# A change to a kernel

A Trainium2 kernel in Tile. Each change is traced through the code before it is run; then its result is given, and at the end why.

## The inputs

The reference program's inputs, by name, type and shape:

~~~text
x: float32 [32, 256, 256]
ctx_1024: float32 [32, 256, 256]
L0_xattn_Wq: float32 [256, 256]
L0_xattn_Wk: float32 [256, 256]
L0_xattn_Wv: float32 [256, 256]
L1_xattn_norm1_w: float32 [256]
L1_xattn_norm1_b: float32 [256]
L1_xattn_norm2_w: float32 [256]
L1_xattn_norm2_b: float32 [256]
L1_xattn_norm3_w: float32 [256]
L1_xattn_norm3_b: float32 [256]
L1_xattn_gamma1: float32 [256]
L1_xattn_gamma2: float32 [256]
L1_xattn_fc1_w: float32 [4, 256]
L1_xattn_fc1_b: float32 [4]
L1_xattn_fc2_w: float32 [256, 4]
L1_xattn_fc2_b: float32 [256]
~~~

## The kernel

This version passes the check below.

~~~python
from contextlib import ExitStack
import concourse.bass as bass
import concourse.tile as tile
from concourse import mybir
from concourse._compat import with_exitstack
from concourse.masks import make_identity
F32 = mybir.dt.float32
I32 = mybir.dt.int32
AF = mybir.ActivationFunctionType
ALU = mybir.AluOpType
AX = mybir.AxisListType
PSUM = bass.MemoryType.PSUM
P = 128
D = 256
NC = D // P
NH = 16
DK = D // NH
FH = 4
EPS = 1e-5
QB = 4
SL = 32
@with_exitstack
def tile_xattn_seq(
    ctx: ExitStack,
    tc: tile.TileContext,
    x: bass.AP,
    mem: bass.AP,
    wq: bass.AP,
    wk_w: bass.AP,
    wv: bass.AP,
    n1w: bass.AP,
    n1b: bass.AP,
    n2w: bass.AP,
    n2b: bass.AP,
    n3w: bass.AP,
    n3b: bass.AP,
    g1: bass.AP,
    g2: bass.AP,
    fc1w: bass.AP,
    fc1b: bass.AP,
    fc2w: bass.AP,
    fc2b: bass.AP,
    out: bass.AP,
):
    nc = tc.nc
    B = x.shape[0]
    NQ = B // QB
    NT = B * NC
    TQ = QB * NC
    NM, NK = FH + 1, FH + 2
    ctx.enter_context(tc.manual_schedule())
    const = ctx.enter_context(tc.tile_pool(name="const", bufs=1))
    small = ctx.enter_context(tc.tile_pool(name="small", bufs=3))
    ps = ctx.enter_context(tc.tile_pool(name="ps", bufs=2, space=PSUM))
    l0_stage, l0_psum, ps1_stage = (ExitStack() for _ in range(3))
    wk = ctx.enter_context(tc.tile_pool(name="work", bufs=2, side="right"))
    ld = ctx.enter_context(tc.tile_pool(name="ld", bufs=4, side="right"))
    l0 = l0_stage.enter_context(tc.tile_pool(name="l0", bufs=1))
    ps0 = l0_psum.enter_context(tc.tile_pool(name="ps0", bufs=1, space=PSUM))
    def bank(tag, name):
        return ps.tile([P, NC, D], F32, tag=tag, name=name)
    x_all = const.tile([P, B, NC, D], F32)
    skip = x_all.rearrange("p b t d -> p (b t) d")
    cq_of = {}
    def by_tokens(src):
        return src.rearrange("b (p t) d -> p b t d", t=NC)
    def load_c(q, first=0, queue=nc.sync):
        if q not in cq_of:
            cq_of[q] = ld.tile([P, QB, NC, D], F32, tag="cq", name=f"cq_{q}")
        n = 1 if first else QB
        lo = q * QB + (1 if first == 2 else 0)
        hi = q * QB + (1 if first == 1 else QB)
        queue.dma_start(cq_of[q][:, lo - q * QB : hi - q * QB], by_tokens(mem[lo:hi]))
    def load_x(lo, hi):
        nc.sync.dma_start(x_all[:, lo:hi], by_tokens(x[lo:hi]))
    load_x(0, 1)
    load_c(0, 1)
    w_nat = {}
    for name, w in (("q", wq), ("k", wk_w), ("v", wv)):
        w_nat[name] = wk.tile([P, NC, D], F32, tag="e", name=f"w{name}_nat", bufs=4)
        nc.scalar.dma_start(w_nat[name], w.rearrange("(c p) d -> p c d", p=P))
    vec = l0.tile([4 * NC, P], F32)
    def load_vec(i, v):
        nc.sync.dma_start(vec[NC * i : NC * (i + 1), :], v.rearrange("(c p) -> c p", p=P))
    load_vec(0, n1w)
    load_c(0, 2)
    for i, v in enumerate((n1b, n2w, n2b)):
        load_vec(i + 1, v)
    fc1_nat = l0.tile([FH, D], F32)
    nc.sync.dma_start(fc1_nat, fc1w)
    fc2_nat = l0.tile([P, NC, FH], F32)
    nc.sync.dma_start(fc2_nat, fc2w.rearrange("(c p) h -> p c h", p=P))
    m5 = const.tile([NM, D], F32)
    nc.sync.dma_start(m5[FH:NM, :], fc2b.unsqueeze(0))
    load_c(1)
    def rows(name, v, n):
        t = (l0 if name == "w3r" else const).tile([n, D], F32, name=name)
        nc.sync.dma_start(t, v.partition_broadcast(n))
        return t
    w3r = rows("w3r", n3w, NM)
    k6 = const.tile([NK, D], F32)
    nc.sync.dma_start(k6[NM:NK, :], n3b.unsqueeze(0))
    fc1b_bc = l0.tile([P, FH], F32)
    nc.sync.dma_start(fc1b_bc, fc1b.partition_broadcast(P))
    g1r, g2r = rows("g1r", g1, NM), rows("g2r", g2, NM)
    load_c(2)
    w2_bc = const.tile([P, D], F32)
    nc.sync.dma_start(w2_bc, n2w.partition_broadcast(P))
    tail = const.tile([NM, D], F32)
    nc.gpsimd.memset(tail, 0.0)
    nc.sync.dma_start(tail[FH:NM, :], n3b.unsqueeze(0))
    bias2 = const.tile([NM, D], F32)
    nc.gpsimd.memset(bias2, 0.0)
    nc.sync.dma_start(bias2[FH:NM, :], n2b.unsqueeze(0))
    load_x(1, 2 * QB)
    load_c(3)
    for q in range(2, NQ):
        load_x(q * QB, (q + 1) * QB)
    zeros = l0.tile([P, D], F32)
    nc.vector.memset(zeros, 0.0)
    idle = bank("et", "p_idle")
    for i in range(4):
        nc.tensor.matmul(idle[:, i % NC, :], zeros[:, 0:P], zeros, start=True, stop=True)
    ident = const.tile([P, P], F32)
    make_identity(nc, ident)
    wqT = l0.tile([P, NC, D], F32)
    wkT = l0.tile([P, NC, D], F32)
    wvT = l0.tile([P, NC, D], F32)
    v1 = l0.tile([P, NC, NH, SL], F32)
    nc.gpsimd.memset(v1, 0.0)
    nc.gpsimd.memset(v1[:, :, :, DK : DK + 1], 1.0)
    ones = l0.tile([P, P], F32)
    nc.gpsimd.memset(ones, 1.0)
    qT = l0.tile([P, QB, D], F32)
    kT = l0.tile([P, QB, D], F32)
    qmT = l0.tile([P, 2, D], F32)
    m_all = l0.tile([P, 2, NC, QB, SL], F32)
    nc.gpsimd.memset(m_all, 0.0)
    row_of = l0.tile([P, SL], F32)
    nc.vector.tensor_reduce(row_of, ident.rearrange("p (h c) -> p c h", c=SL), AX.X, ALU.add)
    half_of = l0.tile([P, 2], F32)
    nc.vector.tensor_reduce(
        half_of, row_of.rearrange("p (e c) -> p e c", c=DK), AX.X, ALU.add
    )
    q_half = l0.tile([P, 2], F32)
    nc.vector.tensor_scalar_mul(q_half, half_of, DK**-0.5)
    ones_at = DK, 0
    att = const.tile([P, NC, D], F32)
    g_sl = const.tile([P, 2, NC, QB, SL], F32)
    n_all = const.tile([P, NQ, NC, QB, NM], F32)
    fc1T = const.tile([P, NC, SL], F32)
    nc.gpsimd.memset(fc1T, 0.0)
    nc.gpsimd.memset(g_sl, 0.0)
    nc.gpsimd.memset(g_sl[:, :, :, :, FH:NM], 1.0)
    def turned(src, tag, name, psum=None):
        pt = psum(f"pt_{name}") if psum else bank(tag, f"pt_{name}")
        for dc in range(NC):
            for t in range(NC):
                nc.tensor.transpose(
                    pt[:, dc, t * P : (t + 1) * P], src[:, t, dc * P : (dc + 1) * P], ident
                )
        return pt
    def statistics(st, src):
        for t in range(NC):
            nc.vector.bn_stats(st[:, t, :], src[:, t, :])
    def moments(st, n, name, eng=None):
        eng = eng or nc.gpsimd
        def t(what, c=1, bufs=2):
            return small.tile([P, n, c], F32, tag=f"{what}{n}", name=f"{what}_{name}", bufs=bufs)
        sm, df, sq, v4, ve, nm = t("sm", 2), t("df"), t("sq"), t("v4"), t("ve"), t("nmean")
        rs, nmr = t("rs", 1, 3), t("nmr", 1, 3)
        eng.tensor_sub(df, st[:, :, 1:2], st[:, :, 4:5])
        eng.tensor_add(sm, st[:, :, 1:3], st[:, :, 4:6])
        eng.tensor_mul(sq, df, df)
        eng.tensor_scalar(v4, sm[:, :, 1:2], 4.0 / D, 4 * EPS, ALU.mult, ALU.add)
        eng.tensor_add(ve, v4, sq)
        nc.gpsimd.tensor_tensor(
            rs.rearrange("p n o -> p (n o)"),
            ve.rearrange("p n o -> p (n o)"),
            neg_half[:, 0:n],
            ALU.pow,
        )
        def product():
            eng.tensor_scalar(nm, sm[:, :, 0:1], -0.5, 0.0, ALU.mult, ALU.add)
            eng.tensor_mul(nmr, nm, rs)
        if eng is nc.gpsimd:
            product()
            return rs, nmr
        return rs, nmr, product
    neg_half = const.tile([P, 2 * TQ], F32)
    nc.gpsimd.memset(neg_half, -0.5)
    st_of, mc_of, mx_of = {}, {}, {}
    def st_tile(q):
        if q not in st_of:
            st_of[q] = small.tile([P, 2, QB, NC, 6], F32, tag="st", name=f"st_{q}", bufs=5)
        return st_of[q]
    def stats_c(n):
        q, b = n // QB, n % QB
        statistics(st_tile(q - 1)[:, 0, b], cq_of[q][:, b])
    def stats_x(n):
        q, b = n // QB, n % QB
        statistics(st_tile(q)[:, 1, b], x_all[:, n])
    def flat(st):
        return st.rearrange("p b t c -> p (b t) c")
    def moments_c(q):
        rn = moments(flat(st_of[q - 1][:, 0]), TQ, f"c{q}")
        for b in range(QB):
            mc_of[q * QB + b] = *rn, b * NC
    def moments_ahead(q):
        rs, nmr, product = moments(flat(st_of[q - 1][:, 0]), TQ, f"c{q}", nc.vector)
        for b in range(QB):
            mc_of[q * QB + b] = rs, nmr, b * NC
        return product
    def moments_x(q, lo, hi):
        rn = moments(flat(st_of[q][:, 1, lo:hi]), (hi - lo) * NC, f"x{q}_{lo}")
        for b in range(lo, hi):
            mx_of[q * QB + b] = *rn, (b - lo) * NC
    def first_moments(lo, hi):
        q, a, b = lo // QB, lo % QB, (hi - 1) % QB + 1
        rs, nmr, product = moments(
            flat(st_of[q][:, 1, a:b]), (hi - lo) * NC, f"x{q}_{a}", nc.vector
        )
        def ends():
            product()
            for n in range(lo, hi):
                mx_of[n] = rs, nmr, (n - lo) * NC
                norm_x(n)
        return ends
    def moments_both(q):
        rn = moments(st_of[q].rearrange("p k b t c -> p (k b t) c"), 2 * TQ, f"b{q}")
        for b in range(QB):
            mc_of[(q + 1) * QB + b] = *rn, b * NC
            mx_of[q * QB + b] = *rn, TQ + b * NC
    def norm_c(n):
        rs, nmr, i = mc_of.pop(n)
        for t in range(NC):
            row = cq_of[n // QB][:, n % QB, t, :]
            nc.gpsimd.tensor_scalar(
                row, row, rs[:, i + t, :], nmr[:, i + t, :], ALU.mult, ALU.add
            )
    def even_normed(*ns):
        for n in ns:
            rs, nmr, i = mc_of[n]
            row = cq_of[n // QB][:, n % QB, 0, :]
            nc.gpsimd.tensor_scalar(row, row, rs[:, i, :], nmr[:, i, :], ALU.mult, ALU.add)
    def odd_normed(*ns):
        for n in ns:
            rs, nmr, i = mc_of[n]
            row = cq_of[n // QB][:, n % QB, 1, :]
            nc.scalar.activation(
                row, row, AF.Identity, bias=nmr[:, i + 1, :], scale=rs[:, i + 1, :]
            )
    def norm_x(n):
        rs, nmr, i = mx_of.pop(n)
        row = x_all[:, n, 0, :]
        nc.gpsimd.tensor_scalar(row, row, rs[:, i, :], nmr[:, i, :], ALU.mult, ALU.add)
        row = x_all[:, n, 1, :]
        nc.scalar.activation(
            row, row, AF.Identity, bias=nmr[:, i + 1, :], scale=rs[:, i + 1, :]
        )
    nxT_of, nfT_of, col_of, eT_of, e_of = {}, {}, {}, {}, {}
    def turn_c(n, copy=nc.vector.tensor_copy, psum=None):
        q, b = n // QB, n % QB
        if b == 0:
            nxT_of[q] = wk.tile([P, QB, NC, D], F32, tag="nxT", name=f"nxT_{q}", bufs=2)
        copy(nxT_of[q][:, b], turned(cq_of[q][:, b], "tp", f"c_{n}", psum))
    def by_columns(psum, name, weights, moving, copy=nc.vector.tensor_copy):
        pg = psum(f"p{name}")
        for kc in range(NC):
            for b in range(QB):
                nc.tensor.matmul(
                    pg[SL * b : SL * (b + 1), 0, :],
                    weights(kc, b),
                    moving[:, b, kc, :],
                    start=(kc == 0),
                    stop=(kc == NC - 1),
                )
        t = wk.tile([P, D], F32, tag="col", name=f"col_{name}", bufs=3)
        copy(t, pg[:, 0, :])
        return t
    def tokens_first(psum, src, name):
        pt = psum(f"pt_{name}")
        for t in range(NC):
            nc.tensor.transpose(pt[:, 0, t * P : (t + 1) * P], src[:, t * P : (t + 1) * P], ident)
        return pt[:, 0, :].rearrange("p (t b c) -> p t b c", t=NC, c=SL)
    x0T = wk.tile([P, NC, D], F32, tag="nfT", name="x0T", bufs=3)
    c0T = wk.tile([P, NC, D], F32, tag="nfT", name="c0T", bufs=3)
    nc.vector.tensor_copy(x0T, turned(x_all[:, 0], "tp", "x0"))
    nc.scalar.copy(wqT, turned(w_nat["q"], "tp", "wq"))
    nc.vector.tensor_copy(c0T, turned(cq_of[0][:, 0], "et", "c0"))
    nc.scalar.copy(wkT, turned(w_nat["k"], "et", "wk"))
    def project(what, wt, src, k):
        pp = bank("tp", f"pp_{what}{k}")
        for dc in range(NC):
            nc.tensor.matmul(
                pp[:, 0, :],
                wt[:, dc, P * k : P * (k + 1)],
                src[:, dc, :],
                start=(dc == 0),
                stop=(dc == NC - 1),
            )
        return pp[:, 0, :]
    def project_queries(k, by_scalar):
        pp = project("q", wqT, x0T, k)
        for e in range(2):
            dst = qT[:, 2 * k + e, :]
            if by_scalar:
                nc.scalar.activation(
                    dst, pp, AF.Identity, bias=zeros[:, 0:1], scale=q_half[:, e : e + 1]
                )
            else:
                nc.vector.tensor_scalar(
                    dst, pp, half_of[:, e : e + 1], DK**-0.5, ALU.mult, ALU.mult
                )
    def project_keys(k):
        pp = project("k", wkT, c0T, k)
        for e in range(2):
            at = ones_at[e]
            nc.scalar.activation(
                kT[:, 2 * k + e, :],
                pp,
                AF.Identity,
                bias=row_of[:, at : at + 1],
                scale=half_of[:, e : e + 1],
            )
    def turn_values():
        nc.scalar.copy(wvT, turned(w_nat["v"], "tp", "wv"))
    def project_values(t, copy):
        pp = bank("tp", f"pp_v{t}")
        for dc in range(NC):
            nc.tensor.matmul(
                pp[:, t, :],
                c0T[:, dc, t * P : (t + 1) * P],
                wvT[:, dc, :],
                start=(dc == 0),
                stop=(dc == NC - 1),
            )
        copy(v1[:, t, :, 0:DK], pp[:, t, :].rearrange("p (h e) -> p h e", e=DK))
    def pair_products(*pairs):
        for t in range(NC):
            for p, lhs, rhs, dst in pairs:
                for i in range(2):
                    r = SL * (p % 2 * 2 + i)
                    nc.tensor.matmul(
                        dst[i][:, t, :],
                        lhs[r : r + SL, t * P : (t + 1) * P],
                        rhs[r : r + SL, :],
                        start=True,
                        stop=True,
                    )
    head_banks = [0]
    def four_banks(name):
        at = head_banks[0]
        head_banks[0] = (at + QB) % 6
        return [
            ps0.tile([P, NC, D], F32, tag=f"h{i}", name=f"{name}_{i}")
            if i < QB
            else bank("et", f"{name}_{i}")
            for i in ((at + n) % 6 for n in range(QB))
        ]
    spare = [0]
    def free_bank(name):
        spare[0] += 1
        i = 2 + spare[0] % 2
        return ps0.tile([P, NC, D], F32, tag=f"h{i}", name=name)
    def head_of(j, i):
        return 8 * (j // 2) + 2 * i + j % 2
    def head_queries(j):
        sq = four_banks(f"sq{j}")
        qk = qT[:, j, :], kT[:, j, :]
        pair_products((0, *qk, sq[0:2]), (1, *qk, sq[2:4]))
        return sq
    def head_maxima(j, sq, heads):
        for i in heads:
            nc.vector.tensor_reduce(
                m_all[:, j % 2, :, i, ones_at[j % 2]], sq[i], AX.X, ALU.max, negate=True
            )
    def head_less(j):
        pm = bank("tp", f"pm_{j}")
        for t in range(NC):
            nc.tensor.transpose(
                pm[:, 0, t * P : (t + 1) * P],
                m_all[:, j % 2, t].rearrange("p b c -> p (b c)"),
                ident,
            )
        return lambda: nc.vector.tensor_add(qmT[:, j % 2, :], pm[:, 0, :], qT[:, j, :])
    def head_keys(j):
        sk = four_banks(f"sk{j}")
        kq = kT[:, j, :], qmT[:, j % 2, :]
        pair_products((0, *kq, sk[0:2]), (1, *kq, sk[2:4]))
        eT_of[j] = wk.tile([P, QB, NC, D], F32, tag="eTq", name=f"eT_h{j}", bufs=2)
        for i in range(QB):
            nc.scalar.activation(eT_of[j][:, i], sk[i], AF.Exp)
    def tp_bank(name):
        return bank("tp", name)
    def head_values(j, copy=nc.scalar.copy):
        col_of[j] = by_columns(
            tp_bank,
            f"h{j}",
            lambda kt, i: v1[:, kt, head_of(j, i), :],
            eT_of.pop(j),
            copy,
        )
    def head_turned(j):
        pa = tokens_first(tp_bank, col_of.pop(j), f"h{j}")
        def weighted():
            rd = small.tile([P, NC, QB, 1], F32, tag="rdh", name=f"rd_h{j}")
            nc.vector.reciprocal(rd, pa[:, :, :, DK : DK + 1])
            nc.vector.tensor_mul(
                att.rearrange("p t (k i e d) -> p t k i e d", i=QB, e=2, d=DK)[
                    :, :, j // 2, :, j % 2, :
                ],
                pa[:, :, :, 0:DK],
                rd.to_broadcast([P, NC, QB, DK]),
            )
        return weighted
    vecT = l0.tile([P, 4 * NC], F32)
    f1T = l0.tile([P, NC * FH], F32)
    wq2 = const.tile([P, NC], F32)
    bq = const.tile([P, NC], F32)
    fc1b_all = const.tile([P, FH], F32)
    b1f = l0.tile([P, NC, FH], F32)
    att_scale = D**-0.5
    w1c, b1c, w2c, b2c = (vecT[:, NC * i : NC * (i + 1)] for i in range(4))
    def setup_fc1():
        pt = bank("tp", "pt_vec")
        nc.tensor.transpose(pt[:, 0, 0 : 4 * NC], vec, ident[0 : 4 * NC, 0 : 4 * NC])
        for dc in range(NC):
            nc.tensor.transpose(
                pt[:, 1, dc * FH : (dc + 1) * FH],
                fc1_nat[:, dc * P : (dc + 1) * P],
                ident[0:FH, 0:FH],
            )
        nc.scalar.copy(vecT, pt[:, 0, 0 : 4 * NC])
        nc.scalar.copy(f1T, pt[:, 1, 0 : NC * FH])
        for dc in range(NC):
            pf = f1T[:, dc * FH : (dc + 1) * FH]
            for dst, v, factor in ((fc1T[:, dc, 0:FH], w1c, 2.0), (b1f[:, dc, :], b1c, 1.0)):
                nc.gpsimd.tensor_scalar(
                    dst, pf, v[:, dc : dc + 1], factor, ALU.mult, ALU.mult
                )
    def setup_queries():
        w1s = l0.tile([P, NC], F32)
        nc.gpsimd.tensor_scalar(w1s, w1c, 2 * att_scale, 0.0, ALU.mult, ALU.add)
        nc.gpsimd.tensor_mul(bq, b2c, w1s)
        nc.gpsimd.tensor_mul(wq2, w2c, w1s)
        nc.gpsimd.tensor_scalar(wq2, wq2, 2.0, 0.0, ALU.mult, ALU.add)
        nc.gpsimd.tensor_scalar(w2_bc, w2_bc, 2.0, 0.0, ALU.mult, ALU.add)
    def setup_bias():
        pb = bank("tp", "p_b1f")
        for dc in range(NC):
            nc.tensor.matmul(
                pb[:, 0, 0:FH], ones, b1f[:, dc, :], start=(dc == 0), stop=(dc == NC - 1)
            )
        nc.vector.tensor_add(fc1b_all, pb[:, 0, 0:FH], fc1b_bc)
    m5c = l0.tile([NM, D], F32)
    m5_sum = l0.tile([NM, 1], F32)
    m5_nmean = l0.tile([NM, 1], F32)
    def setup_m():
        pt = bank("tp", "pt_m5")
        for dc in range(NC):
            nc.tensor.transpose(pt[0:FH, 0, dc * P : (dc + 1) * P], fc2_nat[:, dc, :], ident)
        nc.scalar.copy(m5[0:FH, :], pt[0:FH, 0, :])
    def setup_rows():
        nc.vector.tensor_reduce(m5_sum, m5, AX.X, ALU.add)
        nc.gpsimd.tensor_scalar(m5_nmean, m5_sum, -1.0 / D, 0.0, ALU.mult, ALU.add)
        nc.gpsimd.tensor_scalar(m5c, m5, m5_nmean, 0.0, ALU.add, ALU.add)
        nc.gpsimd.tensor_mul(k6[0:NM, :], m5c, w3r)
    mkT = l0.tile([P, NC, NM + NK], F32)
    outer = l0.tile([P, NC, NM * NM + NK * NK], F32)
    gram_m = const.tile([P, 1, NM, NM], F32)
    gram_k = const.tile([P, 1, NK, NK], F32)
    def setup_outer():
        pt = bank("tp", "pt_mk")
        for dc in range(NC):
            for src, n, at in ((m5c, NM, 0), (k6, NK, NM)):
                nc.tensor.transpose(
                    pt[:, dc, at : at + n], src[:, dc * P : (dc + 1) * P], ident[0:n, 0:n]
                )
        nc.vector.tensor_copy(mkT, pt[:, :, 0 : NM + NK])
        for dc in range(NC):
            for n, at, to in ((NM, 0, 0), (NK, NM, NM * NM)):
                v = mkT[:, dc, at : at + n]
                nc.gpsimd.tensor_mul(
                    outer[:, dc, to : to + n * n].rearrange("p (i j) -> p i j", j=n),
                    v.unsqueeze(2).to_broadcast([P, n, n]),
                    v.unsqueeze(1).to_broadcast([P, n, n]),
                )
    def setup_gram():
        pg = free_bank("p_gram")
        for dc in range(NC):
            nc.tensor.matmul(
                pg[:, 0, 0 : NM * NM + NK * NK],
                ones,
                outer[:, dc, :],
                start=(dc == 0),
                stop=(dc == NC - 1),
            )
        nc.vector.tensor_scalar_mul(
            gram_m.rearrange("p o i j -> p (o i j)"), pg[:, 0, 0 : NM * NM], 1.0 / D
        )
        nc.vector.tensor_scalar_mul(
            gram_k.rearrange("p o i j -> p (o i j)"),
            pg[:, 0, NM * NM : NM * NM + NK * NK],
            att_scale,
        )
    w_out = const.tile([P, D], F32)
    nc.gpsimd.memset(w_out, 0.0)
    def output_gammas():
        nc.vector.tensor_mul(g1r, g1r, g2r)
        nc.vector.tensor_mul(g2r, g2r, m5)
    def output_bias():
        nc.vector.tensor_mul(tail, tail, g1r)
        nc.vector.tensor_add(g2r, g2r, tail)
    def output_rows():
        nc.vector.tensor_add(g2r, g2r, bias2)
        nc.vector.tensor_mul(g1r, g1r, k6[0:NM, :])
        for j in range(QB):
            nc.sync.dma_start(w_out[SL * j : SL * j + NM, :], g2r)
            nc.sync.dma_start(w_out[SL * j + NM : SL * j + 2 * NM, :], g1r)
    on_scalar = nc.scalar.copy
    by_vector = nc.vector.tensor_copy
    def stats(*ns):
        for n in ns:
            stats_c(n)
    project_queries(0, False)
    project_keys(0)
    turn_values()
    stats(0, 1)
    sq = head_queries(0)
    head_maxima(0, sq, range(QB))
    setup_m()
    project_keys(1)
    project_queries(1, True)
    setup_rows()
    sq = head_queries(1)
    less = head_less(0)
    head_maxima(1, sq, (0,))
    less()
    head_maxima(1, sq, (1, 2, 3))
    setup_fc1()
    project_values(0, on_scalar)
    head_keys(0)
    setup_queries()
    stats(2)
    head_less(1)()
    setup_outer()
    stats(3)
    project_values(1, by_vector)
    moments_c(0)
    even_normed(0, 1, 2, 3)
    sq = head_queries(2)
    stats(4)
    head_maxima(2, sq, (0, 1))
    head_values(0)
    setup_bias()
    head_maxima(2, sq, (2, 3))
    head_keys(1)
    odd_normed(0, 1)
    weighted = head_turned(0)
    stats(5)
    head_less(2)()
    weighted()
    sq = head_queries(3)
    stats(6)
    head_maxima(3, sq, range(QB))
    head_values(1)
    odd_normed(2, 3)
    head_keys(2)
    weighted = head_turned(1)
    stats(7)
    moments_c(1)
    even_normed(4, 5, 6, 7)
    head_less(3)()
    weighted()
    setup_gram()
    head_keys(3)
    stats(8, 9)
    head_values(2, by_vector)
    turn_c(0, by_vector, free_bank)
    turn_c(1, by_vector, free_bank)
    weighted = head_turned(2)
    stats(10)
    weighted()
    odd_normed(4, 5)
    head_values(3)
    turn_c(2, on_scalar, free_bank)
    odd_normed(6, 7)
    stats(11)
    c_ends = moments_ahead(2)
    head_turned(3)()
    turn_c(3, on_scalar, free_bank)
    load_c(4)
    turn_c(4, on_scalar)
    turn_c(5, on_scalar)
    l0_psum.close()
    ps1 = ps1_stage.enter_context(
        tc.tile_pool(name="ps1", bufs=2, space=PSUM, reuse_waits="tile")
    )
    def sm_bank(name):
        return ps1.tile([P, NC, D], F32, tag="sm", name=name)
    def add_attention(lo, hi):
        nc.gpsimd.dma_start(
            x_all[:, lo:hi],
            att.unsqueeze(1).to_broadcast([P, hi - lo, NC, D]),
            accum_op=ALU.add,
        )
    def turn_x(n):
        px = turned(x_all[:, n], "tp", f"x_{n}")
        nfT_of[n] = wk.tile([P, NC, D], F32, tag="nfT", name=f"nfT_{n}", bufs=3)
        for dc in range(NC):
            nc.scalar.activation(
                nfT_of[n][:, dc, :],
                px[:, dc, :],
                AF.Identity,
                bias=bq[:, dc : dc + 1],
                scale=wq2[:, dc : dc + 1],
            )
    def scale_skip(n):
        nc.gpsimd.tensor_mul(
            x_all[:, n], x_all[:, n], w2_bc.unsqueeze(1).to_broadcast([P, NC, D])
        )
    def cross_scores(n):
        nxT, nfT = nxT_of[n // QB][:, n % QB], nfT_of.pop(n)
        sc = ps1.tile([P, NC, D], F32, tag="s", name=f"sc_{n}")
        for qt in range(NC):
            for dc in range(NC):
                nc.tensor.matmul(
                    sc[:, qt, :],
                    nfT[:, dc, qt * P : (qt + 1) * P],
                    nxT[:, dc, :],
                    start=(dc == 0),
                    stop=(dc == NC - 1),
                )
        def softmax():
            nm = small.tile([P, NC], F32, tag="nm", name=f"nm_{n}")
            nc.vector.tensor_reduce(nm, sc, AX.X, ALU.max, negate=True)
            e = wk.tile([P, NC, D], F32, tag="e", name=f"e_{n}", bufs=4)
            for qt in range(NC):
                nc.scalar.activation(e[:, qt, :], sc[:, qt, :], AF.Exp, bias=nm[:, qt : qt + 1])
            e_of[n] = e
        return softmax
    def cross_turned(n):
        q, b = n // QB, n % QB
        if b == 0:
            eT_of[q] = wk.tile([P, QB, NC, D], F32, tag="eTq", name=f"eTq_{q}", bufs=2)
        nc.scalar.copy(eT_of[q][:, b], turned(e_of.pop(n), "et", f"e_{n}"))
    def values(q):
        col_of[q] = by_columns(
            sm_bank,
            f"f{q}",
            lambda kc, b: fc1T[:, kc, :],
            nxT_of[q],
            nc.scalar.copy if q < 2 else nc.vector.tensor_copy,
        )
    def values_turned(q):
        g = tokens_first(sm_bank, col_of.pop(q), f"f{q}")
        nc.vector.tensor_copy(g_sl[:, q % 2, :, :, 0:FH], g[:, :, :, 0:FH])
    def cross_values(q):
        col_of[q] = by_columns(
            sm_bank if q < NQ - 1 else tp_bank, f"v{q}", lambda kc, b: g_sl[:, q % 2, kc, b, :], eT_of.pop(q)
        )
    def cross_weighted(q):
        g = tokens_first(sm_bank if q < NQ - 1 else tp_bank, col_of.pop(q), f"v{q}")
        nc.vector.tensor_copy(n_all[:, q], g[:, :, :, 0:NM])
    def add_first(n):
        nc.vector.tensor_add(x_all[:, n], x_all[:, n], att)
        stats_x(n)
    add_attention(QB, 2 * QB)
    add_first(0)
    ends = first_moments(0, 1)
    turn_c(6, by_vector)
    values(0)
    turn_c(7, on_scalar)
    c_ends()
    load_c(5)
    add_first(1)
    ends()
    values_turned(0)
    values(1)
    turn_x(0)
    odd_normed(8, 9)
    ends = first_moments(1, 2)
    add_attention(2 * QB, 3 * QB)
    add_first(2)
    ends()
    values_turned(1)
    even_normed(8, 9)
    ends = first_moments(2, 3)
    l0_stage.close()
    late = ctx.enter_context(tc.tile_pool(name="late", bufs=1, reuse_waits="tile"))
    v_sl = late.tile([P, NQ, NC, QB, SL], F32)
    u_sl = late.tile([P, NQ, NC, QB, SL], F32)
    t_sl = late.tile([P, NQ, NC, QB, SL], F32)
    HQ = NQ // 2
    zeroed = [
        *((sl[:, k * HQ : (k + 1) * HQ], 0.0) for sl in (v_sl, u_sl, t_sl) for k in range(2)),
        (v_sl[:, :, :, :, FH:NM], 1.0),
        (u_sl[:, :, :, :, NM : NK + 1], 1.0),
    ]
    scaled_at = [25, 26, 26, 27, 27, 28, 29, 29, 31, 31, 32, 32, 32, 32]
    def first_step(s, between=()):
        q, b = s // QB, s % QB
        if b == 0 and 2 <= q and q + 4 < NQ:
            load_c(q + 4)
        if s in (2, 3):
            add_attention((s + 1) * QB, (s + 2) * QB)
        elif b == 0 and 0 < q < NQ - 4:
            add_attention((q + 4) * QB, (q + 5) * QB)
        late_turn = s in (27, 29, 31)
        if 0 <= s - 2 < B and not late_turn:
            cross_turned(s - 2)
        if s < QB:
            stats_c(s + 3 * QB)
        if 2 <= s < 2 * QB:
            for n in (2 * s, 2 * s + 1):
                stats_x(n)
            if s < QB:
                ends = first_moments(2 * s, 2 * s + 2)
        if QB <= s and s + 3 * QB < B:
            stats_c(s + 3 * QB)
        if s >= 2 * QB and s + 2 * QB < B:
            stats_x(s + 2 * QB)
        if b == QB - 1 and 4 <= q + 2 < NQ:
            if q + 3 < NQ:
                moments_both(q + 2)
            else:
                moments_x(q + 2, 0, QB)
        if QB < s < B - 1:
            turn_x(s + 1)
        for n in {9: (12,), 10: (13, 14), 11: (15,)}.get(s, ()):
            norm_x(n)
        if 3 * QB <= s < B - 2 * QB:
            norm_x(s + QB)
        elif B - 2 * QB < s <= B - QB:
            norm_x(s + QB - 1)
        if s + QB < B and s >= QB:
            turn_c(s + QB)
        for n in {7: (13,), 8: (14, 15), 9: (16, 17), 10: (18,)}.get(s, ()):
            norm_c(n)
        if 2 * QB + 2 < s < B - 2 * QB:
            norm_c(s + 2 * QB)
        for n, at in enumerate(scaled_at):
            if s == at:
                scale_skip(n)
        if 2 * QB <= s < 2 * QB + len(zeroed):
            nc.gpsimd.memset(*zeroed[s - 2 * QB])
        if b == 2 and 1 < q < NQ:
            values_turned(q)
        if b == 1 and 1 < q < NQ:
            values(q)
        if b == 2 and 0 < q <= NQ:
            cross_values(q - 1)
        if b == 3 and 0 < q <= NQ:
            cross_weighted(q - 1)
        for f, *args in between:
            f(*args)
        if s < B:
            softmax = cross_scores(s)
            if s <= QB:
                turn_x(s + 1)
            if s == 0:
                add_first(3)
            softmax()
        if late_turn:
            cross_turned(s - 2)
        if s in (1, 2):
            even_normed(s + 2 * QB + 1)
            odd_normed(s + 2 * QB + 1)
        if s in (2, 3):
            ends()
        elif s == QB:
            moments_x(2, 0, 2)
        elif s == QB + 1:
            norm_x(2 * QB)
            moments_x(2, 2, QB)
        elif s == QB + 2:
            norm_x(2 * QB + 1)
            moments_c(3)
            norm_x(2 * QB + 2)
            norm_c(3 * QB)
        elif s == QB + 3:
            norm_x(2 * QB + 3)
        elif s == 2 * QB:
            moments_both(3)
    n_flat = n_all.rearrange("p g t b c -> p (g t b) c")
    v_flat = v_sl.rearrange("p g t b c -> p (g t b) c")
    u_flat = u_sl.rearrange("p g t b c -> p (g t b) c")
    t_flat = t_sl.rearrange("p g t b c -> p (g t b) c")
    def hidden(lo, hi):
        ts, n = slice(lo * TQ, hi * TQ), (hi - lo) * TQ
        rd = small.tile([P, n, 1], F32, tag=f"rdf{n}", name=f"rd_f{lo}", bufs=1)
        nc.vector.reciprocal(rd, n_flat[:, ts, FH:NM])
        pre = small.tile([P, n, FH], F32, tag=f"pre{n}", name=f"pre_{lo}", bufs=1)
        nc.vector.tensor_mul(pre, n_flat[:, ts, 0:FH], rd.to_broadcast([P, n, FH]))
        pre2 = small.tile([P, n, FH], F32, tag=f"pre2{n}", name=f"pre2_{lo}", bufs=1)
        nc.vector.tensor_add(pre2, pre, fc1b_all.unsqueeze(1).to_broadcast([P, n, FH]))
        return lambda: nc.scalar.activation(v_flat[:, ts, 0:FH], pre2, AF.Gelu)
    TG = 2 * TQ
    def rows_of(k):
        ts = slice(k * TG, (k + 1) * TG)
        return v_flat[:, ts, 0:NM], u_flat[:, ts, 0:NK], t_flat[:, ts, 0:NK]
    third = {}
    def times_gram(src, gram, n, name):
        w = late.tile([P, TG, n, n], F32, tag=f"w{n}", name=f"w_{name}", bufs=1)
        nc.gpsimd.tensor_mul(
            w, src.unsqueeze(2).to_broadcast([P, TG, n, n]), gram.to_broadcast([P, TG, n, n])
        )
        return w
    def third_a(k):
        third[k] = times_gram(rows_of(k)[0], gram_m, NM, f"m{k}")
    def third_b(k):
        vg = small.tile([P, TG, NM], F32, tag="vg3", name=f"vg3_{k}", bufs=2)
        nc.vector.tensor_reduce(vg, third.pop(k), AX.X, ALU.add)
        vgv = small.tile([P, TG, NM], F32, tag="vgv3", name=f"vgv3_{k}", bufs=2)
        nc.gpsimd.tensor_mul(vgv, vg, rows_of(k)[0])
        third[k] = vgv
    def third_c(k):
        v5, u6, _ = rows_of(k)
        var = small.tile([P, TG], F32, tag="var3", name=f"var3_{k}", bufs=2)
        nc.vector.tensor_reduce(var, third.pop(k), AX.X, ALU.add)
        ve = small.tile([P, TG], F32, tag="ve3", name=f"ve3_{k}", bufs=2)
        nc.gpsimd.tensor_scalar(ve, var, 0.0, EPS, ALU.max, ALU.add)
        r3 = small.tile([P, TG, 1], F32, tag="r3", name=f"r3_{k}", bufs=2)
        nc.gpsimd.tensor_tensor(
            r3.rearrange("p t o -> p (t o)"), ve, neg_half[:, 0:TG], ALU.pow
        )
        nc.gpsimd.tensor_mul(u6[:, :, 0:NM], v5, r3.to_broadcast([P, TG, NM]))
        third[k] = times_gram(u6, gram_k, NK, f"k{k}")
    def third_d(k):
        nc.vector.tensor_reduce(rows_of(k)[2], third.pop(k), AX.X, ALU.add)
    ut_of, vt_of, pvt_of = {}, {}, {}
    def slots_first(dst, sl):
        for t in range(NC):
            nc.tensor.transpose(
                dst[:, t * P : (t + 1) * P], sl[:, t, :, :].rearrange("p b c -> p (b c)"), ident
            )
    def turn_u(g, copy=nc.scalar.copy):
        pt = bank("tp", f"pt_u{g}")
        slots_first(pt[:, 0, :], u_sl[:, g])
        slots_first(pt[:, 1, :], t_sl[:, g])
        ut_of[g] = late.tile([P, NC, D], F32, tag="ut", name=f"ut_{g}", bufs=3)
        copy(ut_of[g], pt)
    def turn(what, sl, g, copy=nc.scalar.copy):
        pt = bank("tp", f"pt_{what}{g}")
        slots_first(pt[:, 0, :], sl[:, g])
        vt_of[what, g] = late.tile([P, D], F32, tag=f"{what}t", name=f"{what}t_{g}", bufs=2)
        copy(vt_of[what, g], pt[:, 0, :])
    def turn_v(g, copy=nc.scalar.copy):
        turn("v", v_sl, g, copy)
    def turn_t(g, copy=nc.scalar.copy):
        turn("t", t_sl, g, copy)
    def by_queries(p, dst):
        ut = ut_of[p // 2]
        return p, ut[:, 1, :], ut[:, 0, :], dst
    def by_keys(p, dst):
        return p, ut_of[p // 2][:, 0, :], vt_of["t", p // 2], dst
    def to_output(p, dst):
        return p, vt_of["v", p // 2], w_out, dst
    def self_values(g):
        pvt_of[g] = by_columns(
            tp_bank, f"u{g}", lambda kt, b: u_sl[:, g, kt, b, :], eT_of.pop(NQ + g), nc.scalar.copy
        )
    def self_weighted(g):
        pvt = pvt_of.pop(g)
        pt = bank("tp", f"pt_a{g}")
        for t in range(NC):
            nc.tensor.transpose(pt[:, 0, t * P : (t + 1) * P], pvt[:, t * P : (t + 1) * P], ident)
        return pt[:, 0, :].rearrange("p (n c) -> p n c", c=SL)
    def divide(g, pa):
        rd = small.tile([P, TQ, 1], F32, tag="rd2", name=f"rd2_{g}")
        nc.vector.reciprocal(rd, pa[:, :, NM : NM + 1])
        nc.vector.tensor_mul(
            v_flat[:, g * TQ : (g + 1) * TQ, NM : 2 * NM],
            pa[:, :, 0:NM],
            rd.to_broadcast([P, TQ, NM]),
        )
    def two_banks(name):
        return [sm_bank(f"{name}_{i}") for i in range(2)]
    def early_scores(g):
        first = [bank("et", f"sc0_{2 * g}_{i}") for i in range(2)]
        second = two_banks(f"sc0_{2 * g + 1}")
        pair_products(by_queries(2 * g, first), by_queries(2 * g + 1, second))
        for b, sc in enumerate(first + second):
            nc.vector.tensor_reduce(t_sl[:, g, :, b, NK], sc, AX.X, ALU.max, negate=True)
    def early_weights(g):
        first = [bank("et", f"sc1_{2 * g}_{i}") for i in range(2)]
        second = two_banks(f"sc1_{2 * g + 1}")
        pair_products(by_keys(2 * g, first), by_keys(2 * g + 1, second))
        eT_of[NQ + g] = ld.tile([P, QB, NC, D], F32, tag="cq", name=f"eT2_{g}")
        for b, sc in enumerate(first + second):
            nc.scalar.activation(eT_of[NQ + g][:, b], sc, AF.Exp)
    gelu_of = {}
    def hide(lo, hi):
        gelu_of[lo] = hidden(lo, hi)
    def activate(lo):
        gelu_of.pop(lo)()
    between = {
        20: [(hide, 0, 4)],
        24: [(output_gammas,)],
        25: [(output_bias,)],
        27: [(output_rows,)],
        28: [(turn_t, 0, by_vector), (hide, 4, 6)],
        29: [(early_weights, 0)],
        30: [(turn_t, 1, by_vector)],
        31: [(self_values, 0)],
    }
    beside = {
        20: [(activate, 0), (third_a, 0)],
        21: [(third_b, 0), (third_a, 1)],
        22: [(third_c, 0), (third_b, 1)],
        24: [(third_d, 0), (third_c, 1)],
        25: [(turn_u, 0, by_vector)],
        26: [(turn_u, 1, by_vector), (early_scores, 0), (third_d, 1)],
        28: [(activate, 4), (third_a, 2), (early_scores, 1)],
        29: [(third_b, 2), (turn_u, 2, by_vector)],
        30: [(third_c, 2), (early_scores, 2)],
        31: [(turn_u, 3, by_vector), (third_d, 2)],
    }
    for s in range(B):
        first_step(s, between.get(s, ()))
        if s < 2:
            ends()
            if s == 0:
                ends = first_moments(3, 4)
        for f, *args in beside.get(s, ()):
            f(*args)
    ps1_stage.close()
    ps2 = ctx.enter_context(tc.tile_pool(name="ps2", bufs=1, space=PSUM, reuse_waits="tile"))
    def pair_bank(tag, name):
        t = ps2.tile([P, 2, NC, D], F32, tag=tag, name=name)
        return t, [t[:, i] for i in range(2)]
    def scores_max(p, sc):
        b = p % 2 * 2
        nc.vector.tensor_reduce(
            t_sl[:, p // 2, :, b : b + 2, NK].rearrange("p t b -> p b t"),
            sc,
            AX.X,
            ALU.max,
            negate=True,
        )
    def weights(p, sc):
        if p % 2 == 0:
            eT_of[NQ + p // 2] = ld.tile([P, QB, NC, D], F32, tag="cq", name=f"eT2_{p // 2}")
        b = p % 2 * 2
        nc.scalar.activation(eT_of[NQ + p // 2][:, b : b + 2], sc, AF.Exp)
    def out_banks(p):
        return [bank("et", f"po_{p}_{i}") for i in range(2)]
    def output(p, po):
        if isinstance(po, list):
            for i in range(2):
                n = 2 * p + i
                nc.vector.tensor_add(x_all[:, n], po[i], x_all[:, n])
        else:
            xs = x_all[:, 2 * p : 2 * p + 2]
            nc.vector.tensor_add(xs, po, xs)
        nc.sync.dma_start(by_tokens(out[2 * p : 2 * p + 2]), x_all[:, 2 * p : 2 * p + 2])
    first_step(B)
    first_step(B + 1)
    sc, banks = pair_bank("s1", "sc1_2")
    pair_products(by_keys(2, banks))
    weights(2, sc)
    first_step(B + 2)
    pa = self_weighted(0)
    divide(0, pa)
    for j in range(3, NQ):
        turn_t(j - 1)
        if j == 3:
            turn_v(0, by_vector)
        sc0, b0 = pair_bank("s0", f"sc0_{2 * j}")
        sc1, b1 = pair_bank("s1", f"sc1_{2 * j - 3}")
        pair_products(by_queries(2 * j, b0), by_keys(2 * j - 3, b1))
        scores_max(2 * j, sc0)
        if j > 3:
            turn_v(j - 3)
        weights(2 * j - 3, sc1)
        if j == 3:
            first_step(B + 3)
            hide(6, 8)
            activate(6)
            third_a(3)
        if j + 1 < NQ:
            turn_u(j + 1)
        po = out_banks(2 * j - 6)
        sc0, b0 = pair_bank("s0", f"sc0_{2 * j + 1}")
        pair_products(to_output(2 * j - 6, po), by_queries(2 * j + 1, b0))
        if j < NQ - 1:
            output(2 * j - 6, po)
            scores_max(2 * j + 1, sc0)
        else:
            scores_max(2 * j + 1, sc0)
            output(2 * j - 6, po)
        self_values(j - 2)
        if j == NQ - 1:
            break
        if j == 3:
            third_b(3)
        if j == 4:
            third_d(3)
        sc1, b1 = pair_bank("s1", f"sc1_{2 * j - 2}")
        po = out_banks(2 * j - 5)
        pair_products(by_keys(2 * j - 2, b1), to_output(2 * j - 5, po))
        weights(2 * j - 2, sc1)
        pa = self_weighted(j - 2)
        output(2 * j - 5, po)
        divide(j - 2, pa)
        if j == 3:
            third_c(3)
        done = len(scaled_at) + max(3 * (j - 3), 4 * (j - 3) - 2)
        for n in range(done, min(done + (3 if j < 5 else 4), B)):
            scale_skip(n)
    for n in range(len(scaled_at) + 14, B):
        scale_skip(n)
    g = NQ - 1
    sc1, b1 = pair_bank("s1", f"sc1_{2 * g - 2}")
    pair_products(by_keys(2 * g - 2, b1))
    weights(2 * g - 2, sc1)
    turn_t(g)
    sc0, b0 = pair_bank("s0", f"sc1_{2 * g - 1}")
    pair_products(by_keys(2 * g - 1, b0))
    pa = self_weighted(g - 2)
    weights(2 * g - 1, sc0)
    divide(g - 2, pa)
    sc1, b1 = pair_bank("s1", f"sc1_{2 * g}")
    po = out_banks(2 * g - 5)
    pair_products(by_keys(2 * g, b1), to_output(2 * g - 5, po))
    output(2 * g - 5, po)
    turn_v(g - 2)
    weights(2 * g, sc1)
    self_values(g - 1)
    sc0, b0 = pair_bank("s0", f"sc1_{2 * g + 1}")
    po = out_banks(2 * g - 4)
    pair_products(by_keys(2 * g + 1, b0), to_output(2 * g - 4, po))
    weights(2 * g + 1, sc0)
    pa = self_weighted(g - 1)
    divide(g - 1, pa)
    output(2 * g - 4, po)
    po1, b1 = pair_bank("s1", f"po_{2 * g - 3}")
    pair_products(to_output(2 * g - 3, b1))
    turn_v(g - 1)
    output(2 * g - 3, po1)
    self_values(g)
    po = out_banks(2 * g - 2)
    po1, b1 = pair_bank("s0", f"po_{2 * g - 1}")
    pair_products(to_output(2 * g - 2, po), to_output(2 * g - 1, b1))
    pa = self_weighted(g)
    divide(g, pa)
    output(2 * g - 2, po)
    turn_v(g)
    output(2 * g - 1, po1)
    po = out_banks(2 * g)
    po1, b1 = pair_bank("s1", f"po_{2 * g + 1}")
    pair_products(to_output(2 * g, po), to_output(2 * g + 1, b1))
    output(2 * g, po)
    output(2 * g + 1, po1)
_INS = [
    "x",
    "ctx_1024",
    "L0_xattn_Wq",
    "L0_xattn_Wk",
    "L0_xattn_Wv",
    "L1_xattn_norm1_w",
    "L1_xattn_norm1_b",
    "L1_xattn_norm2_w",
    "L1_xattn_norm2_b",
    "L1_xattn_norm3_w",
    "L1_xattn_norm3_b",
    "L1_xattn_gamma1",
    "L1_xattn_gamma2",
    "L1_xattn_fc1_w",
    "L1_xattn_fc1_b",
    "L1_xattn_fc2_w",
    "L1_xattn_fc2_b",
]
_OUTS = [((32, 256, 256), "float32")]
def kernel(**inputs):
    import numpy as _np
    import concourse.bacc as _bacc
    import concourse.tile as _tile
    from concourse import mybir as _mybir
    from concourse.bass_utils import run_bass_kernel_spmd as _run
    nc = _bacc.Bacc("TRN2", target_bir_lowering=False, num_devices=1)
    arrays, args = {}, []
    for name in _INS:
        a = _np.ascontiguousarray(inputs[name])
        arrays[f"in_{name}_dram"] = a
        args.append(
            nc.dram_tensor(
                f"in_{name}_dram", a.shape, _mybir.dt.from_np(a.dtype), kind="ExternalInput"
            ).ap()
        )
    for i, (shape, dtype) in enumerate(_OUTS):
        dt = _mybir.dt.from_np(_np.dtype(dtype))
        args.append(nc.dram_tensor(f"out_{i}_dram", shape, dt, kind="ExternalOutput").ap())
    with _tile.TileContext(nc) as tc:
        tile_xattn_seq(tc, *args)
    r = _run(nc, [arrays], core_ids=[0])
    got = tuple(r.results[0][f"out_{i}_dram"] for i in range(len(_OUTS)))
    return got[0]
~~~

## The check

Each version is built for the chip and then run in the instruction-level simulator with its race detector on. The run must end, and the outputs must be finite and agree with the reference within bounds. A version can fail by a data race, a semaphore race, a deadlock, NaN or inf, wrong values, a read of memory that it has not written, or a refusal by the build. The simulator fills memory that was never written with NaN and refuses most reads of bytes that still belong to an earlier tile. Tile gives a tile its slot at its first write; tiles of one tag take their slots in the order in which the code first writes them, while other ready work may be reordered; a deadlock over slots is found when the kernel is built.

## Change 1, to the kernel above

~~~diff
--- before.py
+++ after.py
@@ -114,7 +114,7 @@
     nc.sync.dma_start(bias2[FH:NM, :], n2b.unsqueeze(0))
     load_x(1, 2 * QB)
     load_c(3)
-    for q in range(2, NQ):
+    for q in range(2, NQ - 2):
         load_x(q * QB, (q + 1) * QB)
     zeros = l0.tile([P, D], F32)
     nc.vector.memset(zeros, 0.0)
@@ -263,7 +263,10 @@
         q, b = n // QB, n % QB
         if b == 0:
             nxT_of[q] = wk.tile([P, QB, NC, D], F32, tag="nxT", name=f"nxT_{q}", bufs=2)
-        copy(nxT_of[q][:, b], turned(cq_of[q][:, b], "tp", f"c_{n}", psum))
+        pt = turned(cq_of[q][:, b], "tp", f"c_{n}", psum)
+        if copy is None:
+            return lambda: nc.vector.tensor_copy(nxT_of[q][:, b], pt)
+        copy(nxT_of[q][:, b], pt)
     def by_columns(psum, name, weights, moving, copy=nc.vector.tensor_copy):
         pg = psum(f"p{name}")
         for kc in range(NC):
@@ -358,10 +361,9 @@
             else bank("et", f"{name}_{i}")
             for i in ((at + n) % 6 for n in range(QB))
         ]
-    spare = [0]
+    spare = [3, 2, 3, 0, 1, 2, 3]
     def free_bank(name):
-        spare[0] += 1
-        i = 2 + spare[0] % 2
+        i = spare.pop(0)
         return ps0.tile([P, NC, D], F32, tag=f"h{i}", name=name)
     def head_of(j, i):
         return 8 * (j // 2) + 2 * i + j % 2
@@ -477,7 +479,7 @@
                 nc.tensor.transpose(
                     pt[:, dc, at : at + n], src[:, dc * P : (dc + 1) * P], ident[0:n, 0:n]
                 )
-        nc.vector.tensor_copy(mkT, pt[:, :, 0 : NM + NK])
+        nc.scalar.copy(mkT, pt[:, :, 0 : NM + NK])
         for dc in range(NC):
             for n, at, to in ((NM, 0, 0), (NK, NM, NM * NM)):
                 v = mkT[:, dc, at : at + n]
@@ -496,13 +498,10 @@
                 start=(dc == 0),
                 stop=(dc == NC - 1),
             )
-        nc.vector.tensor_scalar_mul(
-            gram_m.rearrange("p o i j -> p (o i j)"), pg[:, 0, 0 : NM * NM], 1.0 / D
-        )
-        nc.vector.tensor_scalar_mul(
-            gram_k.rearrange("p o i j -> p (o i j)"),
-            pg[:, 0, NM * NM : NM * NM + NK * NK],
-            att_scale,
+        nm = NM * NM
+        nc.scalar.mul(gram_m.rearrange("p o i j -> p (o i j)"), pg[:, 0, 0:nm], 1.0 / D)
+        nc.scalar.mul(
+            gram_k.rearrange("p o i j -> p (o i j)"), pg[:, 0, nm : nm + NK * NK], att_scale
         )
     w_out = const.tile([P, D], F32)
     nc.gpsimd.memset(w_out, 0.0)
@@ -546,7 +545,7 @@
     head_less(1)()
     setup_outer()
     stats(3)
-    project_values(1, by_vector)
+    project_values(1, on_scalar)
     moments_c(0)
     even_normed(0, 1, 2, 3)
     sq = head_queries(2)
@@ -573,26 +572,27 @@
     even_normed(4, 5, 6, 7)
     head_less(3)()
     weighted()
-    setup_gram()
     head_keys(3)
     stats(8, 9)
-    head_values(2, by_vector)
+    head_values(2)
+    setup_gram()
+    stats(10)
     turn_c(0, by_vector, free_bank)
-    turn_c(1, by_vector, free_bank)
+    odd_normed(4)
+    head_values(3)
+    odd_normed(5)
+    stats(11)
     weighted = head_turned(2)
-    stats(10)
     weighted()
-    odd_normed(4, 5)
-    head_values(3)
+    turn_c(1, on_scalar, free_bank)
+    weighted = head_turned(3)
+    weighted()
     turn_c(2, on_scalar, free_bank)
-    odd_normed(6, 7)
-    stats(11)
-    c_ends = moments_ahead(2)
-    head_turned(3)()
     turn_c(3, on_scalar, free_bank)
     load_c(4)
-    turn_c(4, on_scalar)
-    turn_c(5, on_scalar)
+    odd_normed(6, 7)
+    turned_4 = turn_c(4, None, free_bank)
+    turn_c(5, on_scalar, free_bank)
     l0_psum.close()
     ps1 = ps1_stage.enter_context(
         tc.tile_pool(name="ps1", bufs=2, space=PSUM, reuse_waits="tile")
@@ -669,18 +669,20 @@
     add_attention(QB, 2 * QB)
     add_first(0)
     ends = first_moments(0, 1)
+    turned_4()
     turn_c(6, by_vector)
     values(0)
     turn_c(7, on_scalar)
-    c_ends()
     load_c(5)
+    ends()
+    c_ends = moments_ahead(2)
     add_first(1)
-    ends()
     values_turned(0)
     values(1)
     turn_x(0)
     odd_normed(8, 9)
     ends = first_moments(1, 2)
+    c_ends()
     add_attention(2 * QB, 3 * QB)
     add_first(2)
     ends()
@@ -703,14 +705,16 @@
         q, b = s // QB, s % QB
         if b == 0 and 2 <= q and q + 4 < NQ:
             load_c(q + 4)
-        if s in (2, 3):
-            add_attention((s + 1) * QB, (s + 2) * QB)
-        elif b == 0 and 0 < q < NQ - 4:
-            add_attention((q + 4) * QB, (q + 5) * QB)
+            if q == 2:
+                load_x((NQ - 2) * QB, B)
+        if s in (2, QB):
+            add_attention((s // 2 + 2) * QB, (s // 2 + 3) * QB)
+        elif b == 0 and 1 < q < NQ - 3:
+            add_attention((q + 3) * QB, (q + 4) * QB)
         late_turn = s in (27, 29, 31)
         if 0 <= s - 2 < B and not late_turn:
             cross_turned(s - 2)
-        if s < QB:
+        if s < 2:
             stats_c(s + 3 * QB)
         if 2 <= s < 2 * QB:
             for n in (2 * s, 2 * s + 1):
@@ -735,7 +739,7 @@
         elif B - 2 * QB < s <= B - QB:
             norm_x(s + QB - 1)
         if s + QB < B and s >= QB:
-            turn_c(s + QB)
+            turn_c(s + QB, on_scalar if s < QB + 2 else by_vector)
         for n in {7: (13,), 8: (14, 15), 9: (16, 17), 10: (18,)}.get(s, ()):
             norm_c(n)
         if 2 * QB + 2 < s < B - 2 * QB:
@@ -764,6 +768,8 @@
             softmax()
         if late_turn:
             cross_turned(s - 2)
+        if s in (2, 3):
+            stats_c(s + 3 * QB)
         if s in (1, 2):
             even_normed(s + 2 * QB + 1)
             odd_normed(s + 2 * QB + 1)
~~~

### Trace

1. Hunks in order.
- The `load_x` loop stops at group 5; x_all rows 24..31 are left for later.
- `turn_c` with `copy is None` returns a lambda holding PSUM tile `pt`.
- `free_bank` pops from `[3, 2, 3, 0, 1, 2, 3]`; tags h0..h3.
- mkT, gram_m, gram_k and the second value projection are evacuated on the scalar engine.
- The head tail is reordered: `setup_gram`, `stats`, `turn_c`, `odd_normed`; `moments_ahead(2)` is removed there; `turn_c(4, None, free_bank)` and `turn_c(5, ..., free_bank)` use ps0.
- After ps1 opens: `turned_4()`, `ends()` earlier, `moments_ahead(2)` placed here, `c_ends()` moved down.
- first_step: late `load_x`, new `add_attention` schedule, `stats_c` for 14 and 15 later, copy engine of `turn_c`.

2. Late x load. NQ = 8, so `load_x((NQ - 2) * QB, B)` at s = 8 writes rows 24..31. Does anything touch them earlier? `add_attention`: s = 2 gives (12,16), s = 4 gives (16,20), s = 8 gives (20,24), s = 12 gives (24,28), s = 16 gives (28,32). With the two early calls (4,8) and (8,12), every group from 1 up is added once, and 24..31 only after s = 8. `stats_x(s + 2 * QB)` reaches 16 at s = 8 (added at s = 4), 20 at s = 12 (added at s = 8), 24 at s = 16 (added at s = 12), 28 at s = 20 (added at s = 16). The accumulate touches rows of `x_all` that the load writes earlier in the code, so the accumulate waits on the load. On the sync queue the load follows `load_c(6)`, whose slot holds cq_2, last read by `turn_c(8..11)` at s = 4..7. Nothing circular there.

3. Bank list. The pops are setup_gram 3, turn_c 0..5 taking 2, 3, 0, 1, 2, 3: seven calls for seven entries. `four_banks` starts at 0, 4, 2, 0, 4, 2, 0, 4 for sq0, sq1, sk0, sq2, sk1, sq3, sk2, sk3; so sk3 takes et, et, h0, h1 and sk2 h0..h3. The gram's h3 follows the exponentials of sk2 written above it. turn_c(1) reuses h3 after the two `nc.scalar.mul` reads; turn_c(2) and (3) reuse h0, h1 after the sk3 exponentials; turn_c(4) reuses h2 after the vector copy of turn_c(0), and turn_c(5) h3 after turn_c(1). Each reader precedes the next writer in the code.

4. Scalar evacuations. `nc.scalar.copy(mkT, pt[...])` and `nc.scalar.mul(gram_m..., pg[...], 1.0 / D)` read PSUM on ScalarE and write fp32 SBUF, which the engine table of the Trainium skill's page "PSUM — Partial Sum Buffer" allows. Their consumers come later: `outer` directly after, the grams from s = 20. `project_values(1, on_scalar)` fills v1 before `head_values(0)`.

5. Context tiles. cq_0 is released after `turn_c(3)`, which precedes `load_c(4)`; cq_1 after `turn_c(7)`, which precedes `load_c(5)`. `odd_normed(4)`, `(5)`, `(6, 7)` all stand before turn_c(4), (5), (6), and their moments come from `moments_c(1)`, which runs `product()` at once on GpSimd. stats 8..11 each appear once: `stats(8, 9)`, `stats(10)`, `stats(11)`.

6. The deferred copy. `turned_4 = turn_c(4, None, free_bank)` leaves bank h2 unread when `l0_psum.close()` runs and ps1 takes the four banks. Can a ps1 matmul overwrite h2 first? `turned_4()` comes before `values(0)`, the first ps1 writer, and ps1 has `reuse_waits="tile"`, so a wait on the tile's accessors would include the copy if accessors are gathered at the first write. Whether a read after the pool closes is accepted, or whether the waits were taken when the pool closed, is not in the printed lines. It stays a possible fault, not a certain one. nxT_1 itself is fully written before `values(1)`: turn_c(4), (5), (6), (7) all precede it.

7. Moments of group 2. `moments_ahead(2)` calls `moments(..., nc.vector)`. On that path only df, sm, sq, v4, ve and rs are written; nmr is written in `product()` alone, by `eng.tensor_mul(nmr, nm, rs)`, and `product` is returned as `c_ends`. `mc_of[8..11] = rs, nmr, b * NC` is recorded at once, so the dictionary lookup finds the tiles either way. The question is whether `c_ends()` still precedes every reader of nmr.
- Code order now: `ends()`; `c_ends = moments_ahead(2)`; `add_first(1)`; `values_turned(0)`; `values(1)`; `turn_x(0)`; `odd_normed(8, 9)`; `ends = first_moments(1, 2)`; `c_ends()`.
- `odd_normed(8, 9)` issues `nc.scalar.activation(row, row, AF.Identity, bias=nmr[:, i + 1, :], scale=rs[:, i + 1, :])` with i = 0 for n = 8 and i = 2 for n = 9. It reads nmr columns 1 and 3.
- Before the change `c_ends()` stood above `odd_normed(8, 9)`. Now it stands below it. A dependency tracker sees a read with no earlier write, then a write after the read; it cannot turn that into the wanted order.

8. What do those bytes hold? The tag is `nmr8` (n = TQ = 8) with bufs = 3. Its tiles so far are nmr_c0 and nmr_c1; the nmr of c2 is the third tile, and first_moments uses tag nmr2. So the third slot has had no writer, and the tile has no slot until its first write in `c_ends()`. The activation reads an unwritten tile. If it ran, NaN in the bias would fill the odd halves of rows 8 and 9 and reach the outputs through turn_c(8) and turn_c(9). Any reordering permitted elsewhere does not supply a producer for the read.

9. Remaining places. `even_normed(8, 9)` comes after `c_ends()` and is sound; `even_normed`/`odd_normed` for 10 and 11 at s = 1 and 2 likewise. `ends()` for norm_x(0) precedes `turn_x(0)`. stats_c(12), (13) at s = 0, 1 and (14), (15) at the ends of s = 2, 3 precede `moments_c(3)` at s = 6. The `turn_c` engine choice only swaps one PSUM reader for another.

10. Weighing. The certain fault is the read of nmr in `odd_normed(8, 9)` ahead of its only writer `product()`; it occurs on every schedule that respects the code. The late read of h2 after its pool closed is a lesser possibility. NaN on the way would be a consequence of the same unwritten read, and a builder might also object to it. The forecast is a failure by a read of memory that was never written.

Verdict before the run: it reads memory that it has not written, or goes out of bounds (chance of passing: 3 in 100).

### Result

The version read memory that it had not written, or went out of bounds.

~~~text
RuntimeError: Attempt to read data for sbuf tensor nmr_c2_676 (id: 113) accessed memory that's uninitialized
~~~

## Trying a fix

Step 7 found it: the message's nmr_c2 is the `nmr` tile of `moments_ahead(2)`, which `odd_normed(8, 9)` reads as its bias before `c_ends()` writes it. The suffix 676 and id 113 only label that tensor. The product must precede the read.

~~~diff
--- before.py
+++ after.py
@@ -681,7 +681,7 @@
     values(1)
     turn_x(0)
+    c_ends()
     odd_normed(8, 9)
     ends = first_moments(1, 2)
-    c_ends()
     add_attention(2 * QB, 3 * QB)
     add_first(2)
~~~

With `c_ends()` above `odd_normed(8, 9)`, both writes of `product()` precede the bias read and Tile can order them. No tile or bank is added, and no other tile of tag `nmr8` is written between. The bank held by `turned_4` past `l0_psum.close()` remains the main risk: a race there could have been hidden by this earlier stop. Its copy precedes `values(0)` in the code, so a pass is likelier. Chance of passing: 85 in 100.

The patched version passed the check.

The run confirms that calling `c_ends()` above `odd_normed(8, 9)` closes the fault, and that the deferred copy in `turned_4` passes this check; the patched version was not run on a chip. The patch is a cure. It gives up the change's placing of the two products behind `first_moments(1, 2)` on VectorE. The code shows no second place to mend, and no hunk was tested alone.

## Why change 1 failed

For most reads, as for this activation's bias, the bytes of a tile that an instruction reads must be written earlier in code order, since Tile does not by itself make a read depend on a write that comes later in the code. The message reports such a read. Before the change, `c_ends()` stood above the ScalarE read and supplied the bias.

By the code a chip would be harmed too, not run: the odd halves of rows 8 and 9 would be normalised with whatever those bytes held, and `turn_c` would carry this on towards the output.

The trace in hindsight. The forecast was right, by the true cause. Steps 7 and 8 decided it, and they hold. Step 6 left open whether `turned_4()` may read bank h2 after `l0_psum.close()`, because pool behaviour is not in the printed lines. The patched version still has that deferred read and passes, so neither the build nor the simulator objects. The late `load_x`, the bank list and the new `add_attention` schedule also remain in the patched version.

To carry over. When a change moves a deferred closure that finishes a computation, list which tiles only that closure writes and check that every reader still follows the call, even if the tile handles were registered earlier.
